# A change to a kernel

A Trainium2 kernel in raw Bass. Each change is traced through the code before it is run; then its result is given, and at the end why.

## The inputs

The reference program's inputs, by name, type and shape:

~~~text
x: float32 [6250, 64]
src: int32 [206250]
dst: int32 [206250]
edge_attr_4: float32 [206250, 4]
L0_gnn_WM: float32 [4, 128, 64]
L0_gnn_bM: float32 [4, 64]
L0_gnn_WU: float32 [4, 1216, 64]
L0_gnn_bU: float32 [4, 64]
L0_gnn_gamma_t: float32 [4, 64]
L0_gnn_beta_t: float32 [4, 64]
L0_gnn_Wmix: float32 [4, 64, 64]
L0_gnn_bmix: float32 [4, 64]
L0_gnn_gamma_o: float32 [4, 64]
L0_gnn_beta_o: float32 [4, 64]
~~~

## The kernel

This version passes the check below. Parts that the changes do not touch are left out, as marked.

~~~python
import math
from contextlib import ExitStack
import concourse.bass as bass
from concourse import mybir
F32, I32, BF16 = mybir.dt.float32, mybir.dt.int32, mybir.dt.bfloat16
ALU = mybir.AluOpType
ACT = mybir.ActivationFunctionType
AX = mybir.AxisListType
ds = bass.ds
P = 128
N = 6250
E = 206250
D = 64
LAYERS = 4
AGGS = 6
DELTA = 2.5
EPS = 1e-5
TILES = -(-N // P)
TT = TILES + 1
HALF = TT // 2
DUMMY = TILES
LAST = N - (TILES - 1) * P
FC = HALF * P
VALID = ((HALF - 1) * P + LAST, (HALF - 1) * P)
BLOCK = 550
BLOCKS = E // BLOCK
SEARCHES = TILES + 1
ROUND = 64
WIN_STEP, WIN = 16, ROUND + 16
WINDOWS = E // WIN_STEP + 1
WIN_DIRECT = (E - WIN) // WIN_STEP + 1
TAIL0 = WIN_DIRECT * WIN_STEP
TAIL_REAL = E - TAIL0
TAIL = (WINDOWS - WIN_DIRECT - 1) * WIN_STEP + WIN
GROUP, SLOTS = 7, 3
BODY = GROUP * SLOTS
ITERS = -(-(ROUND + -(-E // P)) // BODY)
COLS = ITERS * BODY
FLATC = COLS + ROUND
COUNTING = max(ROUND + 2, ITERS)
BIG_TILES = -(-(E // (ROUND + 1)) // P)
BIG_GROUP = 4
BINS = ROUND + 2
BT = BINS * TILES
SCAN_CHUNKS = 7
SCAN = BT // SCAN_CHUNKS
PAY = D + 4
HUGE = 3.0e38
WIDE = 4 * P
FULL = VALID[1] // WIDE
A_AB, A_U, A_U0, A_MIX, A_BM, A_COL = 0, 128, 704, 768, 832, 896
A_ALL = A_COL + 6
NU = 3 * AGGS // 2
W_AB, W_U0, W_MIX, W_BM, W_COL, W_U = 0, 256, 384, 512, 576, 582
W_ALL = W_U + (2 * NU + 1) * D
C_BMIX, C_GT, C_BT, C_GO, C_BO, C_BU = (W_COL + i for i in range(6))
PAIRS = [(5, 0), (1, 2), (4, 3)]
def build(nc, x, src, dst, WM, bM, WU, bU, gamma_t, beta_t, Wmix, bmix, gamma_o, beta_o, out):
    assert E == BLOCKS * BLOCK and BLOCKS <= 512
    assert BT == SCAN * SCAN_CHUNKS and SCAN <= 512 and VALID[1] == FULL * WIDE
    windows = nc.dram_tensor("windows", (WINDOWS, WIN), I32).ap()
    pos_d = nc.dram_tensor("pos_d", (TILES * P, PAY), F32).ap()
    table = nc.dram_tensor("table", (TILES * P, 2 * D), F32).ap()
    with ExitStack() as ctx:
        def sb(name, shape, dt=F32):
            return ctx.enter_context(nc.sbuf_tensor(name, shape, dt))
        def sem(name):
            return ctx.enter_context(nc.semaphore(name))
# ... lines 69 to 73 left out
        tiny = sb("tiny", [P, 1])
        epsc = sb("epsc", [P, 1])
        weights = sb("weights", [P, LAYERS + 1, A_ALL])
        W = sb("W", [P, W_ALL])
        flat = sb("flat", [P, 3, FLATC], I32)
        colo = sb("colo", [1, TT], I32)
        nid = sb("nid", [P, TILES], I32)
        rank_i = sb("rank_i", [P, TILES], I32)
        scal = sb("scal", [P, 8, TT])
        DEG, RDEN, HAS, AMP, ATT, TMP0, TMP1, LEN = (scal[:, k, :] for k in range(8))
        XP = sb("XP", [P, TILES, PAY])
        acc = sb("acc", [P, 2, TT, 2 * D])
        SS, MM = acc[:, 0, :, :], acc[:, 1, :, :]
        MS = sb("MS", [P, TT, 2 * D])
        B = sb("B", [P, TT, D])
        hT = sb("hT", [P, FC])
        HU = sb("HU", [P, TT, D])
        HUT = sb("HUT", [P, FC])
# ... lines 92 to 94 left out
        SM = sb("SM", [P, 2 * D])
        QM = sb("QM", [P, 2 * D])
        XB = sb("XB", [P, 3 * D])
        MMH = sb("MMH", [P, 2 * D])
        VS = sb("VS", [P, 2 * D])
        negid = sb("negid", [P, P])
        ident = D3[:, 0:P]
        WS = sb("WS", [P, P])
        sums_u = sb("sums_u", [P, HALF])
        sums_o = sb("sums_o", [P, FULL + 1])
        col = sb("col", [P, 16])
        Z = MS[:, :, :].rearrange("p t f -> p (t f)")[:, 0:FC]
        OT = MS[:, :, :].rearrange("p t f -> p (t f)")[:, FC:2 * FC]
        AGT = MS[:, 0:9, :].rearrange("p (c s) n -> p c (s n)", c=3)
        JUNK = HU[:, :, :].rearrange("p t f -> p (t f)")
        bank = [ctx.enter_context(nc.psum_tensor(f"bank{i}", [P, 512], F32)) for i in range(8)]
# ... lines 111 to 116 left out
        LT = sb("LT", [64, 1])
        LT2 = sb("LT2", [P, 1])
        used = [0]
        def small(n, dt=F32, rows=P):
            used[0] += n
            assert used[0] <= FC
            v = HUT[0:rows, used[0] - n:used[0]]
            return v if dt == F32 else v.bitcast(dt)
        nd = small(SEARCHES)
        ndi = small(SEARCHES, I32)
        c1 = small(SEARCHES)
        c2 = small(SEARCHES)
        blki = small(SEARCHES, I32)
        rp = small(SEARCHES)
        key = small(TILES)
        binsi = small(COUNTING, I32)
        start_i = small(TILES, I32)
        win_i = small(TILES, I32)
        offb = small(4 * TILES, I32).rearrange("p (k t) -> p k t", k=4)
        body_k = small(COUNTING)
        tail_i = small(TAIL, I32, rows=1)
        flatHU = HU[:, :, :].rearrange("p t f -> p (t f)")
# ... lines 139 to 147 left out
        flatMS = MS[:, :, :].rearrange("p t f -> p (t f)")
# ... lines 149 to 152 left out
        shrug = B[:, :, :].rearrange("p t f -> p (t f)")[:, 0:10 * BLOCK // 2].bitcast(BF16).rearrange("p (s b) -> p s b", b=BLOCK)
        onehot = flatMS[:, 4096:4096 + BT // 2].bitcast(BF16)
        before = flatMS[:, 0:BT]
        pack = acc[:, :, :, :].rearrange("p a t f -> p (a t f)")[:, 0:TT * 3 * ROUND].bitcast(I32).rearrange("p (t w) -> p t w", w=3 * ROUND)
        past = HU[:, 0:TILES, :].bitcast(I32)
        pay = XP
        names = ("passed big_reset big_mx big_mx2 big_ready big_found big_rows kb_done big_v big_next big_added ld_x ld_w ld_smp smp_done smp_ps c1_done win_st tail_ld "
                 "pool_c dve_c c2_done hot_done ps1 ps1_used ps2 rank_done pos_ld win_ld lenT lt_done colps colo_done "
                 "packed flat_done turns_done its_c sc_pos xp_act h0_done h0_ps h0_ev v a "
                 "w_now w_rest a_ps b_ps b_done tab_ready tab_sc idx_ready added cls "
                 "tile_in v_ps var_done vs_done turned agt hu_ps hut_done mean_done sq_done var_sum fold_ps "
                 "aff1 ws_done zb_done leaky mix_ps z_done ot_done aff2 r_done h_next root fin_ps fin_ev fin_sc").split()
        S = {n: sem(n) for n in names}
        gat = [sem(f"gathered{i}") for i in range(SLOTS)]
        blk_s = [sem(f"block_found{i}") for i in range(7)]
        def wait(eng, s, value):
            eng.wait_ge(S[s] if isinstance(s, str) else s, value)
            if not isinstance(value, int):
                eng.sem_inc(S["passed"])
        def chained(eng, name):
            n = [0]
            def step(ins):
                n[0] += 1
                ins.then_inc(S[name], 1)
                eng.wait_ge(S[name], n[0])
            return step
# ... lines 179 to 181 left out
        BIG_STEPS = 17
        STEPS_ALL = 8
        h3 = hT[:, :].rearrange("p (j n) -> p j n", n=P)
# ... lines 185 to 189 left out
        steps = [slice(m * WIDE, min((m + 1) * WIDE, FC)) for m in range(FULL + 1)]
        def load_offsets(dve, c0):
            _, values = nc.values_load_multi_w_load_instructions(
                flat[0:1, 2, ds(c0, GROUP)], engines=[mybir.EngineType.DVE], min_val=0, max_val=DUMMY * 2 * D,
                skip_runtime_bounds_check_because="flat holds tile numbers up to DUMMY, times 2 * D")
            return values
        @block.sync
        def _(sp):
            with nc.allow_non_contiguous_dma(reason="one sample of each block"):
                sp.dma_start(samples_i[0:1, :], bass.AP(dst.tensor, 0, [[E, 1], [BLOCK, BLOCKS]])).then_inc(S["ld_smp"], 16)
            sp.wait_ge(S["dve_c"], 1)
            full = N // TILES
            sp.dma_start(pay[0:full, :, 0:D], x[0:full * TILES, :].rearrange("(p i) f -> p i f", i=TILES)).then_inc(S["ld_x"], 16)
            rest = N - full * TILES
            sp.dma_start(pay[full:full + 1, 0:rest, 0:D], x[full * TILES:N, :].rearrange("(p i) f -> p i f", p=1)).then_inc(S["ld_x"], 16)
            even = WIN_DIRECT // 16 * 16
            sp.dma_start(windows[0:even, :], bass.AP(src.tensor, 0, [[WIN_STEP, even], [1, WIN]])).then_inc(S["win_st"], 16)
            sp.dma_start(windows[even:WIN_DIRECT, :],
                         bass.AP(src.tensor, even * WIN_STEP, [[WIN_STEP, WIN_DIRECT - even], [1, WIN]])).then_inc(S["win_st"], 16)
            sp.dma_start(tail_i[0:1, 0:TAIL_REAL], src[TAIL0:E].rearrange("(p f) -> p f", p=1)).then_inc(S["tail_ld"], 16)
            sp.wait_ge(S["tail_ld"], 16)
            for i in range(WINDOWS - WIN_DIRECT):
                sp.dma_start(windows[WIN_DIRECT + i:WIN_DIRECT + i + 1, :],
                             tail_i[0:1, i * WIN_STEP:i * WIN_STEP + WIN]).then_inc(S["win_st"], 16)
            sp.wait_ge(S["sc_pos"], 16 * TILES)
            sp.dma_start(XP[:, :, :], pos_d.rearrange("(t p) f -> p t f", p=P)).then_inc(S["pos_ld"], 16)
            sp.wait_ge(S["fin_sc"], 16 * TILES)
        @block.scalar
        def _(act):
            act.wait_ge(S["dve_c"], 1)
            for h in range(2):
                r = slice(64 * h, 64 * h + 64)
                w = weights[r, 0:LAYERS, :]
                act.dma_start(w[:, :, A_AB:A_AB + 64], WM[:, 0:64, :].rearrange("l k n -> k l n")).then_inc(S["ld_w"], 16)
                act.dma_start(w[:, :, A_AB + 64:A_AB + 128], WM[:, 64:128, :].rearrange("l k n -> k l n")).then_inc(S["ld_w"], 16)
                act.dma_start(w[:, :, A_U0:A_U0 + 64], WU[:, 0:64, :].rearrange("l k n -> k l n")).then_inc(S["ld_w"], 16)
                act.dma_start(w[:, :, A_MIX:A_MIX + 64], Wmix.rearrange("l k n -> k l n")).then_inc(S["ld_w"], 16)
                for c, pair in enumerate(PAIRS):
                    for s in range(3):
                        k0 = 64 + s * AGGS * D + pair[h] * D
                        o = A_U + c * 192 + s * 64
                        act.dma_start(w[:, :, o:o + 64], WU[:, k0:k0 + D, :].rearrange("l k n -> k l n")).then_inc(S["ld_w"], 16)
                with nc.allow_non_contiguous_dma(reason="one value per partition"):
                    for o, v in ((C_BMIX, bmix), (C_GT, gamma_t), (C_BT, beta_t), (C_GO, gamma_o), (C_BO, beta_o), (C_BU, bU)):
                        act.dma_start(w[:, :, A_COL - W_COL + o:A_COL - W_COL + o + 1], v.rearrange("l (k n) -> k l n", n=1)).then_inc(S["ld_w"], 16)
            act.dma_start(weights[:, 0:LAYERS, A_BM:A_BM + D], bass.AP(bM.tensor, 0, [[0, P], [D, LAYERS], [1, D]])).then_inc(S["ld_w"], 16)
            act.wait_ge(S["win_ld"], 1)
            nc.scalar.activation(TMP1, DEG, ACT.Ln, bias=onesf[:, 0:1]).then_inc(S["a"], 1)
            act.wait_ge(S["h0_done"], 1)
            nc.scalar.activation(c1[:, 0:TILES], c2[:, 0:TILES], ACT.Sqrt, bias=epsc[:, :], scale=1.0 / D).then_inc(S["a"], 1)
            for j in range(HALF):
                act.wait_ge(S["h0_ps"], j + 1)
                ins = nc.scalar.copy(hT[:, j * P:(j + 1) * P], bank[2 + j % 2][:, 0:P]).then_inc(S["h0_ev"], 1)
                if j % 4 == 3 or j == HALF - 1:
                    act.wait_ge(S["h0_ev"], j + 1)
                    act.sem_inc(S["h_next"])
            act.wait_ge(S["turns_done"], 1)
            with act.Fori(0, TT) as t:
                o = act.value_load(colo[0:1, ds(t, 1)], min_val=0, max_val=COLS)
                wait(act, "packed", t + 1)
                wait(act, "flat_done", t + 1)
                nc.scalar.copy(flat[:, :, ds(o, ROUND)],
                               pack[:, ds(t, 1), :].rearrange("p t (k j) -> p (t k) j", k=3)).then_inc(S["flat_done"], 1)
            its = act.value_load(turns[0:1, 0:1], min_val=1, max_val=ITERS)
            with act.Fori(0, LAYERS) as l:
                for m in range(FULL + 1):
                    t0, n = 8 * m, min(8, TT - 8 * m)
                    wait(act, "a_ps", l * (FULL + 1) + m + 1)
                    a3 = bank[5 + m % 2][:, 0:n * D].rearrange("p (t f) -> p t f", f=D)
                    nc.scalar.copy(MS[:, t0:t0 + n, 0:D], a3)
                    nc.scalar.activation(MS[:, t0:t0 + n, D:2 * D], a3, ACT.Square).then_inc(S["tab_ready"], 1)
                def tile(t):
                    k = l * TILES + t
                    at = ds(t, 1)
                    flat2 = lambda v: v[:, at, :].rearrange("p t f -> p (t f)")
                    end = act.value_load(colo[0:1, ds(t + 1, 1)], min_val=0, max_val=COLS)
                    wait(act, "added", l * its * BODY + end + 1)
                    s, q, b = sums[:, ds(t * (2 * D), D)], sums[:, ds(t * (2 * D) + D, D)], flat2(B)
                    nc.scalar.mul(QM[:, 0:D], q, RDEN[:, at])
                    nc.scalar.activation(QM[:, D:2 * D], s, ACT.Square, scale=RDEN[:, at])
                    nc.scalar.mul(XB[:, 0:D], b, DEG[:, at])
                    nc.scalar.mul(XB[:, D:2 * D], b, HAS[:, at])
                    nc.scalar.mul(XB[:, 2 * D:3 * D], b, HAS[:, at])
                    nc.scalar.mul(MMH[:, :], flat2(MM), HAS[:, at])
                    nc.scalar.mul(D3[:, P:2 * P], ident, AMP[:, at])
                    nc.scalar.mul(D3[:, 2 * P:3 * P], ident, ATT[:, at])
                    nc.scalar.copy(SM[:, 0:D], s)
                    nc.scalar.mul(SM[:, D:2 * D], s, RDEN[:, at]).then_inc(S["tile_in"], 1)
                    wait(act, "v_ps", k + 1)
                    nc.scalar.activation(VS[:, 0:D], bank[0][:, 0:D], ACT.Relu).then_inc(S["var_done"], 1)
                    wait(act, "var_done", k + 1)
                    nc.scalar.activation(VS[:, D:2 * D], VS[:, 0:D], ACT.Sqrt, bias=tiny[:, :]).then_inc(S["vs_done"], 1)
                    for c in range(3):
                        wait(act, "turned", 3 * k + c + 1)
                        nc.scalar.copy(AGT[:, c, :], bank[1 + c][:, 0:3 * P]).then_inc(S["agt"], 1)
# ... lines 285 to 295 left out
                def norm(n, src, scale2):
                    wait(act, "mean_done", l * 2 + n + 1)
                    nc.scalar.activation(JUNK[:, 0:VALID[1]], src[:, 0:VALID[1]], ACT.Square, bias=c_nmu,
                                         accum_out=c_sq[:, 0:1])
                    nc.scalar.activation(JUNK[0:64, rest], src[0:64, rest], ACT.Square, bias=c_nmu[0:64, :],
                                         accum_out=c_sq[0:64, 1:2]).then_inc(S["sq_done"], 1)
                    wait(act, "var_sum", l * 2 + n + 1)
                    nc.scalar.activation(c_std, c_var, ACT.Sqrt, bias=epsc[:, :], scale=scale2 / N).then_inc(S["root"], 1)
# ... lines 304 to 313 left out
        def _(pool):
# ... lines 315 to 338 left out
            for t in range(TILES):
                nc.gpsimd.indirect_dma_start(pack[:, t, 0:WIN], None, windows,
                                             bass.IndirectOffsetOnAxis(ap=win_i[:, t:t + 1], axis=0)).then_inc(blk_s[t // 7], 16)
            pool.wait_ge(S["turns_done"], 1)
            more = pool.value_load(extra[0:1, 0:1], min_val=0, max_val=E // ROUND)
            its = pool.value_load(turns[0:1, 0:1], min_val=1, max_val=ITERS)
            with pool.Fori(0, LAYERS) as l:
                for t in range(TILES):
                    if t % 8 == 0:
                        wait(pool, "tab_ready", l * (FULL + 1) + t // 8 + 1)
                    nc.gpsimd.indirect_dma_start(table, bass.IndirectOffsetOnAxis(ap=nid[:, t:t + 1], axis=0),
                                                 MS[:, t, :], None).then_inc(S["tab_sc"], 16)
                wait(pool, "tab_sc", l * (16 * TILES) + 16 * TILES)
# ... lines 352 to 364 left out
                            nc.gpsimd.inc_swdge_sem([S["big_found"], S["big_rows"]], [16, 16 * ROUND], mode="sub")
                            pool.sem_inc(S["big_reset"])
                    pool.sem_inc(S["passed"])
# ... lines 368 to 379 left out
        def _(dve):
            step = chained(dve, "v")
            def take_next_table_weights(l):
                now = weights[:, l:l + 1, :] if isinstance(l, int) else weights[:, ds(l, 1), :]
                now = now.rearrange("p l w -> p (l w)")
                for h in range(2):
                    r = slice(64 * h, 64 * h + 64)
                    nc.vector.tensor_copy(W[r, W_AB + 64 * h:W_AB + 64 * h + 64], now[r, A_AB:A_AB + D])
                    nc.vector.tensor_copy(W[r, W_AB + P + 64 * h:W_AB + P + 64 * h + 64], now[r, A_AB + D:A_AB + 2 * D])
                nc.vector.tensor_copy(W[:, W_BM:W_BM + D], now[:, A_BM:A_BM + D]).then_inc(S["w_now"], 1)
            nc.vector.memset(onesf[:, :], 1.0)
            nc.vector.memset(ones_bf[:, :], 1.0)
            nc.vector.memset(tiny[:, :], 1e-30)
            nc.vector.memset(epsc[:, :], EPS)
            nc.vector.memset(tail_i[0:1, :], 0)
            nc.vector.memset(W[:, :], 0.0)
            nc.vector.memset(sums_u[:, :], 0.0)
            nc.vector.memset(sums_o[:, :], 0.0)
            nc.vector.memset(col[:, :], 0.0)
            nc.vector.memset(scal[:, :, :], 0.0)
            nc.vector.memset(flat[:, 0:2, :], 0)
            nc.vector.memset(flat[:, 2, :], DUMMY * 2 * D)
            nc.vector.memset(pack[:, DUMMY, 0:2 * ROUND], 0)
            nc.vector.memset(weights[:, LAYERS, :], 0.0)
            nc.vector.memset(pay[96:128, :, :], 0.0).then_inc(S["dve_c"], 1)
            dve.wait_ge(S["dve_c"], 1)
            nc.vector.nop().then_inc(S["flat_done"], 1)
            nc.vector.nop().then_inc(S["big_added"], 1)
            nc.vector.nop().then_inc(S["added"], 1)
            nc.vector.nop().then_inc(S["hut_done"], 1)
            dve.wait_ge(S["ld_smp"], 16)
            nc.vector.tensor_copy(samples[0:1, :], samples_i[0:1, :]).then_inc(S["smp_done"], 1)
            dve.wait_ge(S["pool_c"], 6)
            nc.vector.tensor_copy(binsf[:, :], binsi[:, :])
            nc.vector.tensor_scalar(below_bf[:, :], junk[:, 0:P], -1.0, None, ALU.mult)
            step(nc.vector.tensor_copy(nd[:, :], ndi[:, :]))
            nc.vector.tensor_scalar(negid[:, :], ident, -1.0, None, ALU.mult)
# ... lines 417 to 420 left out
            dve.wait_ge(S["smp_ps"], 1)
            for i in range(SEARCHES):
                ins = nc.vector.tensor_scalar(shrug[:, i % 10, 0:BLOCKS], bank[7][:, 0:BLOCKS], nd[:, i:i + 1], 0.0,
                                              ALU.is_lt, ALU.add, accum_out=c1[:, i:i + 1])
                if i % 10 == 9:
                    step(ins)
                    r = slice(i - 9, i + 1)
                    step(nc.vector.tensor_scalar(c1[:, r], c1[:, r], -1.0, 0.0, ALU.add, ALU.max))
                    nc.vector.tensor_copy(blki[:, r], c1[:, r]).then_inc(S["c1_done"], 1)
# ... lines 430 to 461 left out
            nc.vector.tensor_copy(rank_i[:, :], c2[:, 0:TILES]).then_inc(S["rank_done"], 1)
            dve.wait_ge(S["pos_ld"], 16)
            XC = XP[:, :, :].rearrange("p t f -> p f t")
            nc.vector.tensor_copy(DEG[:, 0:TILES], XC[:, D + 2, :])
# ... lines 466 to 471 left out
            x3 = XP[:, :, 0:D]
            h0 = B[:, 0:TILES, :]
            b3 = [P, TILES, D]
            mean, dev = c1[:, 0:TILES], c2[:, 0:TILES]
            sq3 = flatMS[:, 0:TILES * D].rearrange("p (t f) -> p t f", f=D)
            nc.vector.memset(B[:, TILES, :], 0.0)
            step(nc.vector.tensor_reduce(mean, x3, AX.X, ALU.add))
            step(nc.vector.tensor_scalar(mean, mean, 1.0 / D, None, ALU.mult))
            step(nc.vector.tensor_tensor(h0, x3, mean.unsqueeze(2).to_broadcast(b3), ALU.subtract))
            step(nc.vector.tensor_tensor(sq3, h0, h0, ALU.mult))
            nc.vector.tensor_reduce(dev, sq3, AX.X, ALU.add).then_inc(S["h0_done"], 1)
            dve.wait_ge(S["ld_w"], 16 * (2 * (4 + NU + 6) + 1))
            take_next_table_weights(0)
            dve.wait_ge(S["lenT"], 1)
            nc.vector.tensor_reduce(LT[0:TILES, :], bank[0][0:TILES, 0:P], AX.X, ALU.max).then_inc(S["lt_done"], 1)
            nc.vector.tensor_reduce(LT2[:, :], DEG, AX.X, ALU.max).then_inc(S["big_mx"], 1)
            dve.wait_ge(S["a"], 2)
            step(nc.vector.reciprocal(rp[:, 0:TILES], mean))
            step(nc.vector.tensor_tensor(h0, h0, rp[:, 0:TILES].unsqueeze(2).to_broadcast(b3), ALU.mult))
            nc.vector.tensor_scalar(B[:, :, :], B[:, :, :], 0.0, None, ALU.max).then_inc(S["h0_done"], 1)
            dve.wait_ge(S["big_mx2"], 1)
            step(nc.vector.tensor_reduce(LT2[0:1, :], bank[0][0:1, P:2 * P], AX.X, ALU.max))
            step(nc.vector.tensor_scalar(extra[0:1, :], LT2[0:1, :], -1.0, 0.0, ALU.add, ALU.max))
# ... lines 495 to 501 left out
            nc.vector.tensor_copy(turns[0:1, :], turns_f[0:1, :]).then_inc(S["turns_done"], 1)
# ... lines 503 to 527 left out
            nc.vector.tensor_copy(idx[:, :], flat[:, 0, 0:BODY]).then_inc(S["idx_ready"], SLOTS)
# ... lines 529 to 535 left out
                        def step(ins):
                            count[0] += 1
                            ins.then_inc(S["big_v"], 1)
                            wait(dve, "big_v", n * BIG_STEPS + count[0])
# ... lines 540 to 565 left out
                            nc.vector.tensor_copy(big_idx, nxt[:, ds(q * BIG_GROUP, BIG_GROUP)]).then_inc(S["big_next"], 1)
# ... lines 567 to 576 left out
                    nc.vector.tensor_scalar(kb[:, :], kb[:, :], float(ROUND), None, ALU.add).then_inc(S["kb_done"], 1)
# ... lines 578 to 581 left out
                def step(ins):
                    n_step[0] += 1
                    ins.then_inc(S["cls"], 1)
                    wait(dve, "cls", l * STEPS_ALL + n_step[0])
# ... lines 586 to 597 left out
                nc.vector.tensor_copy(W[:, W_COL:W_U], now[:, A_COL:A_ALL]).then_inc(S["w_rest"], 1)
# ... lines 599 to 620 left out
                def norm(n, parts, scale2, gam, bet):
                    wait(dve, "fold_ps", l * 5 + 2 * n + 1 + (n > 0))
                    step(nc.vector.tensor_reduce(c_sum, bank[7][:, 0:parts], AX.X, ALU.add))
                    nc.vector.tensor_scalar(c_nmu, c_sum, -1.0 / N, None, ALU.mult).then_inc(S["mean_done"], 1)
                    wait(dve, "fold_ps", l * 5 + 2 * n + 2 + (n > 0))
                    nc.vector.tensor_reduce(c_var, bank[7][:, 0:2], AX.X, ALU.add).then_inc(S["var_sum"], 1)
                    wait(dve, "root", l * 2 + n + 1)
                    step(nc.vector.reciprocal(c_rstd, c_std))
                    step(nc.vector.tensor_scalar(c_scale, c_rstd, W[:, gam:gam + 1], math.sqrt(scale2), ALU.mult, ALU.mult))
                    return nc.vector.scalar_tensor_tensor(c_bias, c_nmu, c_scale, W[:, bet:bet + 1], ALU.mult, ALU.add)
# ... lines 631 to 653 left out
                    nc.vector.tensor_tensor(hT[:, r], OT[:, r], hT[:, r], ALU.add).then_inc(S["h_next"], 1)
# ... lines 655 to 661 left out
        def _(pe):
            pe.wait_ge(S["smp_done"], 1)
            pe.wait_ge(S["dve_c"], 1)
            nc.tensor.matmul(bank[7][:, 0:BLOCKS], onesf[0:1, 0:P], samples[0:1, :], start=True, stop=True).then_inc(S["smp_ps"], 1)
            pe.wait_ge(S["hot_done"], 1)
            for k in range(SCAN_CHUNKS):
                nc.tensor.matmul(bank[k][:, 0:SCAN], ones_bf[:, :], onehot[:, k * SCAN:(k + 1) * SCAN],
                                 start=True, stop=True).then_inc(S["ps1"], 1)
            for k in range(SCAN_CHUNKS):
                pe.wait_ge(S["ps1_used"], k + 1)
                nc.tensor.matmul(bank[k][:, 0:SCAN], below_bf[:, :], onehot[:, k * SCAN:(k + 1) * SCAN],
                                 start=True, stop=True).then_inc(S["ps2"], 1)
            pe.wait_ge(S["win_ld"], 1)
            nc.tensor.transpose(bank[0][0:TILES, 0:P], LEN[:, 0:TILES], ident).then_inc(S["lenT"], 1)
            pe.wait_ge(S["lt_done"], 1)
            nc.tensor.matmul(bank[1][0:1, 0:TT], LT[0:TILES, :], prefix[0:TILES, :], start=True, stop=True).then_inc(S["colps"], 1)
            pe.wait_ge(S["big_mx"], 1)
            nc.tensor.transpose(bank[0][0:1, P:2 * P], LT2[:, :], ident).then_inc(S["big_mx2"], 1)
            pe.wait_ge(S["h0_done"], 2)
            for j in range(HALF):
                if j >= 2:
                    pe.wait_ge(S["h0_ev"], j - 1)
                nc.tensor.transpose(bank[2 + j % 2][:, 0:P], B[:, 2 * j:2 * j + 2, :], ident).then_inc(S["h0_ps"], 1)
            with pe.Fori(0, LAYERS) as l:
                def project(out_bank, w, ready, done):
                    for m, r in enumerate(steps):
                        if ready == "tab_ready":
                            wait(pe, "h_next", l * len(steps) + m + 1)
                        if m >= 2:
                            wait(pe, ready, l * (FULL + 1) + m - 1)
                        for j in range(r.start // P, r.stop // P):
                            o = (j % 4) * P
                            ins = nc.tensor.matmul(bank[out_bank + m % 2][:, o:o + P], h3[:, j, :], W[:, w:w + P], start=True, stop=True)
                        ins.then_inc(S[done], 1)
                wait(pe, "w_now", l + 1)
                project(5, W_AB, "tab_ready", "a_ps")
                project(1, W_AB + P, "b_done", "b_ps")
                wait(pe, "b_done", (l + 1) * (FULL + 1))
                wait(pe, "w_rest", l + 1)
                def tile(t, half, last):
                    k = l * TILES + t
                    wait(pe, "tile_in", k + 1)
                    nc.tensor.matmul(bank[0][:, 0:D], ident, QM[:, 0:D], start=True, stop=False)
                    nc.tensor.matmul(bank[0][:, 0:D], negid[:, :], QM[:, D:2 * D], start=False, stop=True).then_inc(S["v_ps"], 1)
                    nc.tensor.matmul(bank[1][:, 0:3 * P], SM[:, :], D3[:, :], start=True, stop=False)
                    nc.tensor.matmul(bank[1][:, 0:3 * P], XB[:, 0:2 * D], D3[:, :], start=False, stop=True).then_inc(S["turned"], 1)
                    nc.tensor.matmul(bank[2][:, 0:3 * P], MMH[:, :], D3[:, :], start=True, stop=False)
                    nc.tensor.matmul(bank[2][:, 0:3 * P], XB[:, D:3 * D], D3[:, :], start=False, stop=True).then_inc(S["turned"], 1)
                    wait(pe, "vs_done", k + 1)
                    nc.tensor.matmul(bank[3][:, 0:3 * P], VS[:, :], D3[:, :], start=True, stop=True).then_inc(S["turned"], 1)
                    for c in range(3):
                        wait(pe, "agt", 3 * k + c + 1)
                        for i in range(3):
                            w = W_U + (2 * (3 * c + i) + (1 - half)) * D
                            ins = nc.tensor.matmul(bank[4][:, 0:P], W[:, w:w + P], AGT[:, c, i * P:(i + 1) * P],
                                                   start=False, stop=last and c == 2 and i == 2)
                    if last:
                        ins.then_inc(S["hu_ps"], 1)
                def own(j):
                    nc.tensor.matmul(bank[4][:, 0:P], W[:, W_U0:W_U0 + P], hT[:, ds(j * P, P)], start=True, stop=False)
# ... lines 722 to 749 left out
_INS = ["x", "src", "dst", "WM", "bM", "WU", "bU", "gamma_t", "beta_t", "Wmix", "bmix", "gamma_o", "beta_o"]
def kernel(**inputs):
# ... lines 752 to 756 left out
    for name in _INS:
        a = np.ascontiguousarray(inputs[name if name in ("x", "src", "dst") else "L0_gnn_" + name])
        arrays[f"in_{name}"] = a
        args.append(nc.dram_tensor(f"in_{name}", a.shape, mybir.dt.from_np(a.dtype), kind="ExternalInput").ap())
    out = nc.dram_tensor("out_x", (N, D), F32, kind="ExternalOutput").ap()
# ... lines 762 to 765 left out
~~~

## The check

Each version is built for the chip and then run in the instruction-level simulator with its race detector on. The run must end, and the outputs must be finite and agree with the reference within bounds. A version can fail by a data race, a semaphore race, a deadlock, NaN or inf, wrong values, a read of memory that it has not written, or a refusal by the build. The simulator fills memory that was never written with NaN and refuses most reads of bytes that still belong to an earlier tile. The race detector takes semaphore waits and drains, with what follows from them, as order. Queue order serves between TensorE's matmuls and transposes, except in the row-tile case below; on another engine it does not order a compute instruction's write after an earlier compute instruction's read, whatever the distance. It also counts as data races, when nothing orders them, two engines on one PSUM bank and 32-partition quadrant, reads included; two matmuls from different row tiles of one tiling mode into one bank and quadrant; and two Pool instructions in which different Q7 cores both read or both write the same 16 partitions, the cores being counted from each operand's start partition. A wait on an engine's compute instruction covers its earlier compute instructions. Most reads of SBUF or PSUM bytes last written under another tensor's name are refused, padding included.

## Change 1, to the kernel above

~~~diff
--- before.py
+++ after.py
@@ -128,6 +128,7 @@
         c2 = small(SEARCHES)
         blki = small(SEARCHES, I32)
         rp = small(SEARCHES)
+        ndh = small(SEARCHES)
         key = small(TILES)
         binsi = small(COUNTING, I32)
         start_i = small(TILES, I32)
@@ -150,16 +151,18 @@
         samples = flatHU[0:1, BLOCKS:2 * BLOCKS]
         found = flatMS[:, 0:7 * BLOCK].rearrange("p (s b) -> p s b", b=BLOCK).bitcast(I32)
         junk = flatMS[:, 7 * BLOCK:7 * BLOCK + P]
-        shrug = B[:, :, :].rearrange("p t f -> p (t f)")[:, 0:10 * BLOCK // 2].bitcast(BF16).rearrange("p (s b) -> p s b", b=BLOCK)
+        flatB = B[:, :, :].rearrange("p t f -> p (t f)")
+        shrug = flatB[:, 0:10 * BLOCK // 2].bitcast(BF16).rearrange("p (s b) -> p s b", b=BLOCK)
+        signs = flatB[:, 5 * BLOCK:5 * BLOCK + BLOCKS].bitcast(BF16).rearrange("p (s b) -> p s b", s=2)
         onehot = flatMS[:, 4096:4096 + BT // 2].bitcast(BF16)
         before = flatMS[:, 0:BT]
         pack = acc[:, :, :, :].rearrange("p a t f -> p (a t f)")[:, 0:TT * 3 * ROUND].bitcast(I32).rearrange("p (t w) -> p t w", w=3 * ROUND)
         past = HU[:, 0:TILES, :].bitcast(I32)
         pay = XP
-        names = ("passed big_reset big_mx big_mx2 big_ready big_found big_rows kb_done big_v big_next big_added ld_x ld_w ld_smp smp_done smp_ps c1_done win_st tail_ld "
+        names = ("passed big_reset big_mx big_mx2 big_ready big_found big_rows kb_done big_v big_next big_added ld_x ld_w ld_smp smp_done smp_ps ndh_done c1_ps c1_done win_st tail_ld "
                  "pool_c dve_c c2_done hot_done ps1 ps1_used ps2 rank_done pos_ld win_ld lenT lt_done colps colo_done "
                  "packed flat_done turns_done its_c sc_pos xp_act h0_done h0_ps h0_ev v a "
-                 "w_now w_rest a_ps b_ps b_done tab_ready tab_sc idx_ready added cls "
+                 "w_now w_rest a_ps b_ps b_done tab_ready tab_first tab_sc idx_ready added cls "
                  "tile_in v_ps var_done vs_done turned agt hu_ps hut_done mean_done sq_done var_sum fold_ps "
                  "aff1 ws_done zb_done leaky mix_ps z_done ot_done aff2 r_done h_next root fin_ps fin_ev fin_sc").split()
         S = {n: sem(n) for n in names}
@@ -202,6 +205,23 @@
             sp.dma_start(pay[0:full, :, 0:D], x[0:full * TILES, :].rearrange("(p i) f -> p i f", i=TILES)).then_inc(S["ld_x"], 16)
             rest = N - full * TILES
             sp.dma_start(pay[full:full + 1, 0:rest, 0:D], x[full * TILES:N, :].rearrange("(p i) f -> p i f", p=1)).then_inc(S["ld_x"], 16)
+            for h in range(2):
+                r = slice(64 * h, 64 * h + 64)
+                w = weights[r, 0:LAYERS, :]
+                sp.dma_start(w[:, :, A_AB:A_AB + 64], WM[:, 0:64, :].rearrange("l k n -> k l n")).then_inc(S["ld_w"], 16)
+                sp.dma_start(w[:, :, A_AB + 64:A_AB + 128], WM[:, 64:128, :].rearrange("l k n -> k l n")).then_inc(S["ld_w"], 16)
+                sp.dma_start(w[:, :, A_U0:A_U0 + 64], WU[:, 0:64, :].rearrange("l k n -> k l n")).then_inc(S["ld_w"], 16)
+                sp.dma_start(w[:, :, A_MIX:A_MIX + 64], Wmix.rearrange("l k n -> k l n")).then_inc(S["ld_w"], 16)
+                for c, pair in enumerate(PAIRS):
+                    for s in range(3):
+                        k0 = 64 + s * AGGS * D + pair[h] * D
+                        o = A_U + c * 192 + s * 64
+                        sp.dma_start(w[:, :, o:o + 64], WU[:, k0:k0 + D, :].rearrange("l k n -> k l n")).then_inc(S["ld_w"], 16)
+                with nc.allow_non_contiguous_dma(reason="one value per partition"):
+                    for o, v in ((C_BMIX, bmix), (C_GT, gamma_t), (C_BT, beta_t), (C_GO, gamma_o), (C_BO, beta_o), (C_BU, bU)):
+                        sp.dma_start(w[:, :, A_COL - W_COL + o:A_COL - W_COL + o + 1], v.rearrange("l (k n) -> k l n", n=1)).then_inc(S["ld_w"], 16)
+            sp.dma_start(weights[:, 0:LAYERS, A_BM:A_BM + D], bass.AP(bM.tensor, 0, [[0, P], [D, LAYERS], [1, D]])).then_inc(S["ld_w"], 16)
+            sp.wait_ge(S["c2_done"], SEARCHES)
             even = WIN_DIRECT // 16 * 16
             sp.dma_start(windows[0:even, :], bass.AP(src.tensor, 0, [[WIN_STEP, even], [1, WIN]])).then_inc(S["win_st"], 16)
             sp.dma_start(windows[even:WIN_DIRECT, :],
@@ -211,38 +231,41 @@
             for i in range(WINDOWS - WIN_DIRECT):
                 sp.dma_start(windows[WIN_DIRECT + i:WIN_DIRECT + i + 1, :],
                              tail_i[0:1, i * WIN_STEP:i * WIN_STEP + WIN]).then_inc(S["win_st"], 16)
+            sp.wait_ge(S["tab_ready"], FULL + 1)
+            sp.dma_start(table.rearrange("(p i) f -> p i f", i=TILES), MS[:, 0:TILES, :]).then_inc(S["tab_first"], 16)
             sp.wait_ge(S["sc_pos"], 16 * TILES)
-            sp.dma_start(XP[:, :, :], pos_d.rearrange("(t p) f -> p t f", p=P)).then_inc(S["pos_ld"], 16)
+            sp.dma_start(XP[:, :, :], pos_d.rearrange("(p t) f -> p t f", t=TILES)).then_inc(S["pos_ld"], 16)
             sp.wait_ge(S["fin_sc"], 16 * TILES)
         @block.scalar
         def _(act):
-            act.wait_ge(S["dve_c"], 1)
-            for h in range(2):
-                r = slice(64 * h, 64 * h + 64)
-                w = weights[r, 0:LAYERS, :]
-                act.dma_start(w[:, :, A_AB:A_AB + 64], WM[:, 0:64, :].rearrange("l k n -> k l n")).then_inc(S["ld_w"], 16)
-                act.dma_start(w[:, :, A_AB + 64:A_AB + 128], WM[:, 64:128, :].rearrange("l k n -> k l n")).then_inc(S["ld_w"], 16)
-                act.dma_start(w[:, :, A_U0:A_U0 + 64], WU[:, 0:64, :].rearrange("l k n -> k l n")).then_inc(S["ld_w"], 16)
-                act.dma_start(w[:, :, A_MIX:A_MIX + 64], Wmix.rearrange("l k n -> k l n")).then_inc(S["ld_w"], 16)
-                for c, pair in enumerate(PAIRS):
-                    for s in range(3):
-                        k0 = 64 + s * AGGS * D + pair[h] * D
-                        o = A_U + c * 192 + s * 64
-                        act.dma_start(w[:, :, o:o + 64], WU[:, k0:k0 + D, :].rearrange("l k n -> k l n")).then_inc(S["ld_w"], 16)
-                with nc.allow_non_contiguous_dma(reason="one value per partition"):
-                    for o, v in ((C_BMIX, bmix), (C_GT, gamma_t), (C_BT, beta_t), (C_GO, gamma_o), (C_BO, beta_o), (C_BU, bU)):
-                        act.dma_start(w[:, :, A_COL - W_COL + o:A_COL - W_COL + o + 1], v.rearrange("l (k n) -> k l n", n=1)).then_inc(S["ld_w"], 16)
-            act.dma_start(weights[:, 0:LAYERS, A_BM:A_BM + D], bass.AP(bM.tensor, 0, [[0, P], [D, LAYERS], [1, D]])).then_inc(S["ld_w"], 16)
+            def to_features(turn):
+                act.wait_ge(S["h0_done"], 2 * turn + 1)
+                nc.scalar.activation(c1[:, 0:TILES], c2[:, 0:TILES], ACT.Sqrt, bias=epsc[:, :], scale=1.0 / D).then_inc(S["a"], 1)
+                for j in range(HALF):
+                    act.wait_ge(S["h0_ps"], turn * HALF + j + 1)
+                    nc.scalar.copy(hT[:, j * P:(j + 1) * P], bank[2 + j % 2][:, 0:P]).then_inc(S["h0_ev"], 1)
+                    if turn == 1 and (j % 4 == 3 or j == HALF - 1):
+                        act.wait_ge(S["h0_ev"], HALF + j + 1)
+                        act.sem_inc(S["h_next"])
+            def to_table(m, l):
+                t0, n = 8 * m, min(8, TT - 8 * m)
+                wait(act, "a_ps", l * (FULL + 1) + m + 1)
+                a3 = bank[5 + m % 2][:, 0:n * D].rearrange("p (t f) -> p t f", f=D)
+                nc.scalar.copy(MS[:, t0:t0 + n, 0:D], a3)
+                nc.scalar.activation(MS[:, t0:t0 + n, D:2 * D], a3, ACT.Square).then_inc(S["tab_ready"], 1)
+            act.wait_ge(S["smp_ps"], 1)
+            act.wait_ge(S["ndh_done"], 1)
+            for i in range(SEARCHES):
+                if i >= 2:
+                    act.wait_ge(S["c1_ps"], i - 1)
+                nc.scalar.activation(signs[:, i % 2, :], bank[7][:, 0:BLOCKS], ACT.Sign, bias=ndh[:, i:i + 1], scale=-1.0,
+                                     accum_out=c1[:, i:i + 1]).then_inc(S["c1_ps"], 1)
+            to_features(0)
+            for m in range(FULL + 1):
+                to_table(m, 0)
             act.wait_ge(S["win_ld"], 1)
             nc.scalar.activation(TMP1, DEG, ACT.Ln, bias=onesf[:, 0:1]).then_inc(S["a"], 1)
-            act.wait_ge(S["h0_done"], 1)
-            nc.scalar.activation(c1[:, 0:TILES], c2[:, 0:TILES], ACT.Sqrt, bias=epsc[:, :], scale=1.0 / D).then_inc(S["a"], 1)
-            for j in range(HALF):
-                act.wait_ge(S["h0_ps"], j + 1)
-                ins = nc.scalar.copy(hT[:, j * P:(j + 1) * P], bank[2 + j % 2][:, 0:P]).then_inc(S["h0_ev"], 1)
-                if j % 4 == 3 or j == HALF - 1:
-                    act.wait_ge(S["h0_ev"], j + 1)
-                    act.sem_inc(S["h_next"])
+            to_features(1)
             act.wait_ge(S["turns_done"], 1)
             with act.Fori(0, TT) as t:
                 o = act.value_load(colo[0:1, ds(t, 1)], min_val=0, max_val=COLS)
@@ -252,12 +275,9 @@
                                pack[:, ds(t, 1), :].rearrange("p t (k j) -> p (t k) j", k=3)).then_inc(S["flat_done"], 1)
             its = act.value_load(turns[0:1, 0:1], min_val=1, max_val=ITERS)
             with act.Fori(0, LAYERS) as l:
-                for m in range(FULL + 1):
-                    t0, n = 8 * m, min(8, TT - 8 * m)
-                    wait(act, "a_ps", l * (FULL + 1) + m + 1)
-                    a3 = bank[5 + m % 2][:, 0:n * D].rearrange("p (t f) -> p t f", f=D)
-                    nc.scalar.copy(MS[:, t0:t0 + n, 0:D], a3)
-                    nc.scalar.activation(MS[:, t0:t0 + n, D:2 * D], a3, ACT.Square).then_inc(S["tab_ready"], 1)
+                with act.If(l > 0):
+                    for m in range(FULL + 1):
+                        to_table(m, l)
                 def tile(t):
                     k = l * TILES + t
                     at = ds(t, 1)
@@ -342,13 +362,15 @@
             pool.wait_ge(S["turns_done"], 1)
             more = pool.value_load(extra[0:1, 0:1], min_val=0, max_val=E // ROUND)
             its = pool.value_load(turns[0:1, 0:1], min_val=1, max_val=ITERS)
+            pool.wait_ge(S["tab_first"], 16)
             with pool.Fori(0, LAYERS) as l:
-                for t in range(TILES):
-                    if t % 8 == 0:
-                        wait(pool, "tab_ready", l * (FULL + 1) + t // 8 + 1)
-                    nc.gpsimd.indirect_dma_start(table, bass.IndirectOffsetOnAxis(ap=nid[:, t:t + 1], axis=0),
-                                                 MS[:, t, :], None).then_inc(S["tab_sc"], 16)
-                wait(pool, "tab_sc", l * (16 * TILES) + 16 * TILES)
+                with pool.If(l > 0):
+                    for t in range(TILES):
+                        if t % 8 == 0:
+                            wait(pool, "tab_ready", l * (FULL + 1) + t // 8 + 1)
+                        nc.gpsimd.indirect_dma_start(table, bass.IndirectOffsetOnAxis(ap=nid[:, t:t + 1], axis=0),
+                                                     MS[:, t, :], None).then_inc(S["tab_sc"], 16)
+                    wait(pool, "tab_sc", l * (16 * TILES))
                 with pool.If(more > 0):
                     with pool.Fori(0, more) as k:
                         with pool.Fori(0, BIG_TILES) as t:
@@ -387,46 +409,66 @@
                     nc.vector.tensor_copy(W[r, W_AB + 64 * h:W_AB + 64 * h + 64], now[r, A_AB:A_AB + D])
                     nc.vector.tensor_copy(W[r, W_AB + P + 64 * h:W_AB + P + 64 * h + 64], now[r, A_AB + D:A_AB + 2 * D])
                 nc.vector.tensor_copy(W[:, W_BM:W_BM + D], now[:, A_BM:A_BM + D]).then_inc(S["w_now"], 1)
+            def clear():
+                nc.vector.memset(tiny[:, :], 1e-30)
+                nc.vector.memset(epsc[:, :], EPS)
+                nc.vector.memset(tail_i[0:1, :], 0)
+                nc.vector.memset(W[:, :], 0.0)
+                nc.vector.memset(sums_u[:, :], 0.0)
+                nc.vector.memset(sums_o[:, :], 0.0)
+                nc.vector.memset(col[:, :], 0.0)
+                nc.vector.memset(scal[:, :, :], 0.0)
+                nc.vector.memset(flat[:, 0:2, :], 0)
+                nc.vector.memset(flat[:, 2, :], DUMMY * 2 * D)
+                nc.vector.memset(pack[:, DUMMY, 0:2 * ROUND], 0)
+                step(nc.vector.memset(weights[:, LAYERS, :], 0.0))
+                nc.vector.nop().then_inc(S["flat_done"], 1)
+                nc.vector.nop().then_inc(S["big_added"], 1)
+                nc.vector.nop().then_inc(S["added"], 1)
+                nc.vector.nop().then_inc(S["hut_done"], 1)
+            def layer_norm(turn):
+                x3 = XP[:, :, 0:D]
+                h0 = B[:, 0:TILES, :]
+                b3 = [P, TILES, D]
+                mean, dev = c1[:, 0:TILES], c2[:, 0:TILES]
+                sq3 = flatMS[:, 0:TILES * D] if turn == 0 else flatHU[:, 0:TILES * D]
+                sq3 = sq3.rearrange("p (t f) -> p t f", f=D)
+                step(nc.vector.tensor_reduce(mean, x3, AX.X, ALU.add))
+                step(nc.vector.tensor_scalar(mean, mean, 1.0 / D, None, ALU.mult))
+                if turn == 0:
+                    nc.vector.memset(B[:, TILES, :], 0.0)
+                else:
+                    dve.wait_ge(S["h0_ev"], HALF)
+                step(nc.vector.tensor_tensor(h0, x3, mean.unsqueeze(2).to_broadcast(b3), ALU.subtract))
+                step(nc.vector.tensor_tensor(sq3, h0, h0, ALU.mult))
+                nc.vector.tensor_reduce(dev, sq3, AX.X, ALU.add).then_inc(S["h0_done"], 1)
+                dve.wait_ge(S["a"], 2 * turn + 1)
+                step(nc.vector.reciprocal(rp[:, 0:TILES], mean))
+                step(nc.vector.tensor_tensor(h0, h0, rp[:, 0:TILES].unsqueeze(2).to_broadcast(b3), ALU.mult))
+                nc.vector.tensor_scalar(B[:, :, :], B[:, :, :], 0.0, None, ALU.max).then_inc(S["h0_done"], 1)
             nc.vector.memset(onesf[:, :], 1.0)
             nc.vector.memset(ones_bf[:, :], 1.0)
-            nc.vector.memset(tiny[:, :], 1e-30)
-            nc.vector.memset(epsc[:, :], EPS)
-            nc.vector.memset(tail_i[0:1, :], 0)
-            nc.vector.memset(W[:, :], 0.0)
-            nc.vector.memset(sums_u[:, :], 0.0)
-            nc.vector.memset(sums_o[:, :], 0.0)
-            nc.vector.memset(col[:, :], 0.0)
-            nc.vector.memset(scal[:, :, :], 0.0)
-            nc.vector.memset(flat[:, 0:2, :], 0)
-            nc.vector.memset(flat[:, 2, :], DUMMY * 2 * D)
-            nc.vector.memset(pack[:, DUMMY, 0:2 * ROUND], 0)
-            nc.vector.memset(weights[:, LAYERS, :], 0.0)
             nc.vector.memset(pay[96:128, :, :], 0.0).then_inc(S["dve_c"], 1)
-            dve.wait_ge(S["dve_c"], 1)
-            nc.vector.nop().then_inc(S["flat_done"], 1)
-            nc.vector.nop().then_inc(S["big_added"], 1)
-            nc.vector.nop().then_inc(S["added"], 1)
-            nc.vector.nop().then_inc(S["hut_done"], 1)
             dve.wait_ge(S["ld_smp"], 16)
             nc.vector.tensor_copy(samples[0:1, :], samples_i[0:1, :]).then_inc(S["smp_done"], 1)
             dve.wait_ge(S["pool_c"], 6)
             nc.vector.tensor_copy(binsf[:, :], binsi[:, :])
             nc.vector.tensor_scalar(below_bf[:, :], junk[:, 0:P], -1.0, None, ALU.mult)
             step(nc.vector.tensor_copy(nd[:, :], ndi[:, :]))
+            nc.vector.tensor_scalar(ndh[:, :], nd[:, :], -0.5, None, ALU.add).then_inc(S["ndh_done"], 1)
             nc.vector.tensor_scalar(negid[:, :], ident, -1.0, None, ALU.mult)
             nc.vector.tensor_copy(fold[:, 0:64], ident[:, 0:64])
             step(nc.vector.tensor_copy(fold[:, 64:128], ident[:, 64:128]))
             nc.vector.tensor_tensor(fold[:, 0:64], ident[:, 0:64], ident[:, 64:128], ALU.add)
             step(nc.vector.tensor_tensor(fold[:, 64:128], ident[:, 0:64], ident[:, 64:128], ALU.add))
-            dve.wait_ge(S["smp_ps"], 1)
-            for i in range(SEARCHES):
-                ins = nc.vector.tensor_scalar(shrug[:, i % 10, 0:BLOCKS], bank[7][:, 0:BLOCKS], nd[:, i:i + 1], 0.0,
-                                              ALU.is_lt, ALU.add, accum_out=c1[:, i:i + 1])
-                if i % 10 == 9:
-                    step(ins)
-                    r = slice(i - 9, i + 1)
-                    step(nc.vector.tensor_scalar(c1[:, r], c1[:, r], -1.0, 0.0, ALU.add, ALU.max))
-                    nc.vector.tensor_copy(blki[:, r], c1[:, r]).then_inc(S["c1_done"], 1)
+            for g in range(SEARCHES // 10):
+                dve.wait_ge(S["c1_ps"], 10 * g + 10)
+                r = slice(10 * g, 10 * g + 10)
+                step(nc.vector.tensor_scalar(c1[:, r], c1[:, r], 0.5, 0.5 * BLOCKS - 1.0, ALU.mult, ALU.add))
+                step(nc.vector.tensor_scalar(c1[:, r], c1[:, r], 0.0, None, ALU.max))
+                nc.vector.tensor_copy(blki[:, r], c1[:, r]).then_inc(S["c1_done"], 1)
+                if g == 1:
+                    clear()
             for i in range(SEARCHES):
                 dve.wait_ge(blk_s[i % 7], 16 * (i // 7 + 1))
                 if i >= 10:
@@ -459,7 +501,13 @@
                 step(nc.vector.tensor_tensor(before[:, r], before[:, r], bank[k][:, 0:SCAN], ALU.add))
             step(nc.vector.tensor_tensor(before, before, onehot, ALU.mult))
             step(nc.vector.tensor_reduce(c2[:, 0:TILES], before.rearrange("p (c i) -> p i c", i=TILES), AX.X, ALU.add))
-            nc.vector.tensor_copy(rank_i[:, :], c2[:, 0:TILES]).then_inc(S["rank_done"], 1)
+            step(nc.vector.tensor_copy(rank_i[:, :], c2[:, 0:TILES]))
+            nc.vector.tensor_scalar(start_i[:, :], rank_i[:, :], P.bit_length() - 1, None, ALU.arith_shift_right)
+            step(nc.vector.tensor_scalar(win_i[:, :], rank_i[:, :], P - 1, None, ALU.bitwise_and))
+            nc.vector.scalar_tensor_tensor(rank_i[:, :], win_i[:, :], float(TILES), start_i[:, :], ALU.mult, ALU.add).then_inc(S["rank_done"], 1)
+            dve.wait_ge(S["ld_w"], 16 * (2 * (4 + NU + 6) + 1))
+            take_next_table_weights(0)
+            layer_norm(0)
             dve.wait_ge(S["pos_ld"], 16)
             XC = XP[:, :, :].rearrange("p t f -> p f t")
             nc.vector.tensor_copy(DEG[:, 0:TILES], XC[:, D + 2, :])
@@ -469,26 +517,10 @@
             for k in range(4):
                 nc.vector.tensor_scalar(offb[:, k, :], start_i[:, :], 8 >> k, None, ALU.bitwise_and)
             nc.vector.tensor_copy(nid[:, :], XC[:, D, :])
-            x3 = XP[:, :, 0:D]
-            h0 = B[:, 0:TILES, :]
-            b3 = [P, TILES, D]
-            mean, dev = c1[:, 0:TILES], c2[:, 0:TILES]
-            sq3 = flatMS[:, 0:TILES * D].rearrange("p (t f) -> p t f", f=D)
-            nc.vector.memset(B[:, TILES, :], 0.0)
-            step(nc.vector.tensor_reduce(mean, x3, AX.X, ALU.add))
-            step(nc.vector.tensor_scalar(mean, mean, 1.0 / D, None, ALU.mult))
-            step(nc.vector.tensor_tensor(h0, x3, mean.unsqueeze(2).to_broadcast(b3), ALU.subtract))
-            step(nc.vector.tensor_tensor(sq3, h0, h0, ALU.mult))
-            nc.vector.tensor_reduce(dev, sq3, AX.X, ALU.add).then_inc(S["h0_done"], 1)
-            dve.wait_ge(S["ld_w"], 16 * (2 * (4 + NU + 6) + 1))
-            take_next_table_weights(0)
+            layer_norm(1)
             dve.wait_ge(S["lenT"], 1)
             nc.vector.tensor_reduce(LT[0:TILES, :], bank[0][0:TILES, 0:P], AX.X, ALU.max).then_inc(S["lt_done"], 1)
             nc.vector.tensor_reduce(LT2[:, :], DEG, AX.X, ALU.max).then_inc(S["big_mx"], 1)
-            dve.wait_ge(S["a"], 2)
-            step(nc.vector.reciprocal(rp[:, 0:TILES], mean))
-            step(nc.vector.tensor_tensor(h0, h0, rp[:, 0:TILES].unsqueeze(2).to_broadcast(b3), ALU.mult))
-            nc.vector.tensor_scalar(B[:, :, :], B[:, :, :], 0.0, None, ALU.max).then_inc(S["h0_done"], 1)
             dve.wait_ge(S["big_mx2"], 1)
             step(nc.vector.tensor_reduce(LT2[0:1, :], bank[0][0:1, P:2 * P], AX.X, ALU.max))
             step(nc.vector.tensor_scalar(extra[0:1, :], LT2[0:1, :], -1.0, 0.0, ALU.add, ALU.max))
@@ -660,6 +692,18 @@
                                         XPx[:, 2 * j:2 * j + n, :], ALU.add).then_inc(S["fin_ev"], 1)
         @block.tensor
         def _(pe):
+            def to_features(turn):
+                pe.wait_ge(S["h0_done"], 2 * turn + 2)
+                for j in range(HALF):
+                    if turn or j >= 2:
+                        pe.wait_ge(S["h0_ev"], turn * HALF + j - 1)
+                    nc.tensor.transpose(bank[2 + j % 2][:, 0:P], B[:, 2 * j:2 * j + 2, :], ident).then_inc(S["h0_ps"], 1)
+            def project(m, out_bank, w, done):
+                r = steps[m]
+                for j in range(r.start // P, r.stop // P):
+                    o = (j % 4) * P
+                    ins = nc.tensor.matmul(bank[out_bank + m % 2][:, o:o + P], h3[:, j, :], W[:, w:w + P], start=True, stop=True)
+                ins.then_inc(S[done], 1)
             pe.wait_ge(S["smp_done"], 1)
             pe.wait_ge(S["dve_c"], 1)
             nc.tensor.matmul(bank[7][:, 0:BLOCKS], onesf[0:1, 0:P], samples[0:1, :], start=True, stop=True).then_inc(S["smp_ps"], 1)
@@ -671,31 +715,33 @@
                 pe.wait_ge(S["ps1_used"], k + 1)
                 nc.tensor.matmul(bank[k][:, 0:SCAN], below_bf[:, :], onehot[:, k * SCAN:(k + 1) * SCAN],
                                  start=True, stop=True).then_inc(S["ps2"], 1)
+            to_features(0)
+            for m, r in enumerate(steps):
+                pe.wait_ge(S["h0_ev"], r.stop // P)
+                if m >= 2:
+                    pe.wait_ge(S["tab_ready"], m - 1)
+                project(m, 5, W_AB, "a_ps")
             pe.wait_ge(S["win_ld"], 1)
             nc.tensor.transpose(bank[0][0:TILES, 0:P], LEN[:, 0:TILES], ident).then_inc(S["lenT"], 1)
             pe.wait_ge(S["lt_done"], 1)
             nc.tensor.matmul(bank[1][0:1, 0:TT], LT[0:TILES, :], prefix[0:TILES, :], start=True, stop=True).then_inc(S["colps"], 1)
             pe.wait_ge(S["big_mx"], 1)
             nc.tensor.transpose(bank[0][0:1, P:2 * P], LT2[:, :], ident).then_inc(S["big_mx2"], 1)
-            pe.wait_ge(S["h0_done"], 2)
-            for j in range(HALF):
-                if j >= 2:
-                    pe.wait_ge(S["h0_ev"], j - 1)
-                nc.tensor.transpose(bank[2 + j % 2][:, 0:P], B[:, 2 * j:2 * j + 2, :], ident).then_inc(S["h0_ps"], 1)
+            to_features(1)
+            pe.wait_ge(S["turns_done"], 1)
             with pe.Fori(0, LAYERS) as l:
-                def project(out_bank, w, ready, done):
-                    for m, r in enumerate(steps):
-                        if ready == "tab_ready":
-                            wait(pe, "h_next", l * len(steps) + m + 1)
+                wait(pe, "w_now", l + 1)
+                with pe.If(l > 0):
+                    for m in range(FULL + 1):
+                        wait(pe, "h_next", l * len(steps) + m + 1)
                         if m >= 2:
-                            wait(pe, ready, l * (FULL + 1) + m - 1)
-                        for j in range(r.start // P, r.stop // P):
-                            o = (j % 4) * P
-                            ins = nc.tensor.matmul(bank[out_bank + m % 2][:, o:o + P], h3[:, j, :], W[:, w:w + P], start=True, stop=True)
-                        ins.then_inc(S[done], 1)
-                wait(pe, "w_now", l + 1)
-                project(5, W_AB, "tab_ready", "a_ps")
-                project(1, W_AB + P, "b_done", "b_ps")
+                            wait(pe, "tab_ready", l * (FULL + 1) + m - 1)
+                        project(m, 5, W_AB, "a_ps")
+                for m in range(FULL + 1):
+                    wait(pe, "h_next", l * len(steps) + m + 1)
+                    if m >= 2:
+                        wait(pe, "b_done", l * (FULL + 1) + m - 1)
+                    project(m, 1, W_AB + P, "b_ps")
                 wait(pe, "b_done", (l + 1) * (FULL + 1))
                 wait(pe, "w_rest", l + 1)
                 def tile(t, half, last):
~~~

### Trace

1. Hunks in order.
- `ndh` (50 columns of `HUT`); `signs` in `B`; new semaphores `ndh_done`, `c1_ps`, `tab_first`.
- SP: takes the weight DMAs (`ld_w`), waits `c2_done` before `windows`, stores `MS` to `table` (`tab_first`), loads `pos_d` as `(p t)`.
- ACT: Sign counts from `bank[7]` into `c1`; `to_features` twice (banks 2/3, `hT`, `a`, `h0_ev`, `h_next`); `to_table` for layer 0 moved early, under `If(l > 0)` in the loop.
- Pool: waits `tab_first`; scatter only for l > 0; `tab_sc` target `l*16*TILES`.
- DVE: `clear()` moved later; `layer_norm` twice; `c1` rescaled; `rank_i` remapped through `start_i`, `win_i`.
- PE: `to_features` twice; early projection into banks 5/6; waits `turns_done`; loop split into a conditional A part and a B part into banks 1/2.

2. Constants: TILES 49, TT 50, HALF 25, FC 3200, FULL 6, seven `steps` whose `r.stop // P` are 4, 8, ..., 24, 25. BLOCKS 375, SEARCHES 50.

3. Sign counts. `shrug` takes floats 0..2750 of `B`, `signs` 2750..3125 of 3200: disjoint, 750 bf16 as 2 x 375. Sign(nd - 0.5 - s) is +1 for integer s < nd and -1 otherwise, so the sum is 2c - 375, and 0.5 * sum + 186.5 = c - 1, the old value. Slot `i % 2` is rewritten after `c1_ps >= i - 1`, which is activation i - 2. DVE touches columns 10g..10g+9 after `c1_ps >= 10g + 10`. `ndh` is written before `ndh_done`, which ACT waits for. ACT is the only printed reader of `bank[7]` here, behind `smp_ps`.

4. `clear()` runs at g = 1 and ends in a `step`. Is `tail_i` loaded before its memset? SP loads it after `c2_done >= 50`; the increments of `c2_done` are in left-out lines. `epsc` is read by ACT after `h0_done`, which DVE raises later. `W` is cleared before `take_next_table_weights(0)`, with steps between.

5. Rank remap. Row = (r & 127) * 49 + (r >> 7). r = 0 gives 0; r = 130 gives 2 * 49 + 1 = 99; r = 6271 gives 127 * 49 + 48 = 6271. Loading `(p t)` with t = 49 puts row 99 at p = 2, t = 1, the place the old `(t p)` load gave rank 130. The `step` on `win_i` covers the shift before `rank_i` is rewritten. The products stay below 2^24, exact in the fp32 ALU.

6. `layer_norm(0)`. `sq3` overwrites `before` after its stepped reduce; `dev` overwrites `c2` after the stepped copy into `rank_i`. The wait that orders `ld_x` before this read of `XP` is not among the printed lines. `pay[p, i]` is node 49p + i, and the table store uses `(p i)` with i = 49, so the rows agree. The `pos_ld` DMA rewrites `XP` after `tab_ready >= 7`, which follows `a_ps`, `h0_ev`, `h0_ps` and `h0_done >= 2`.

7. Semaphore counts. `a`: Sqrt 1, Ln 2, Sqrt 3; DVE waits 1 and 3. `h0_done`: 1, 2, 3, 4; ACT waits 1 and 3, PE 2 and 4. `a_ps` and `tab_ready` reach 7 before the loop, so l = 1 starts at 8, as its waits expect. `tab_sc` gains 784 per layer from l = 1, target 784 l. Is there a cycle? `layer_norm(1)` needs `h0_ev >= 25` and `a >= 3`; ACT supplies both without any PE instruction after `lenT`. DVE then gives `lt_done` and `big_mx`, and PE reaches `to_features(1)`. No printed wait is left unmet.

8. Early projection. It reads `W` without a `w_now` wait; `h0_done >= 2` comes from a later DVE instruction than the copies into `W` and covers them. It reads `hT` after `h0_ev >= r.stop // P`. Banks 5/6 were read by DVE in the scan before `h0_done`, and reuse at m >= 2 waits `tab_ready >= m - 1`. `MS` is next written on printed lines by `AGT`, behind `added`; Pool waits `tab_first` before its layer loop, and the gather lines are left out.

9. `to_features(1)`. j = 0 writes `bank[2]` after `h0_ev >= 24`, yet turn 0 last used `bank[2]` at j = 24, count 25. Is that copy covered? The early projection waited `h0_ev >= 25` at m = 6, so it is. j = 2 waits 26, the copy of j = 0; j = 24 waits 48, the copy of j = 22. The turn-1 write of `B` waits `h0_ev >= 25`, which follows all turn-0 transposes.

10. B projection at l = 0. `project(m, 1, W_AB + P, "b_ps")` writes `bank[1 + m % 2]`: m = 0 `bank[1]`, m = 1 `bank[2]`, columns 0..512, all partitions. The last transpose, j = 24, writes `bank[2][:, 0:P]`, and ACT copies it out as `h0_ev` count 50. Is that copy ordered before the m = 1 matmuls? The waits PE has passed at that point:
- `h0_ev >= 48` at most, from `to_features(1)`.
- `turns_done >= 1`: DVE raises it after `big_mx2`, which PE raises before `to_features(1)`. The highest printed DVE wait on `h0_ev` is 25. This wait serves `bank[1]` and `colps`, not the copy. A few lines ahead of the increment are left out.
- `w_now >= 1`: raised before `layer_norm(0)`.
- `h_next >= 2` for m = 1: ACT raises it at j = 7, after `h0_ev >= 33`.
- `b_done` is waited only for m >= 2.
None reaches count 50.

11. What went with the removed block? The old loop ran `project(5, W_AB, "tab_ready", "a_ps")` first, whose m = 6 waited `h_next >= 7`, raised after the last copy. That wait now stands inside `pe.If(l > 0)`, skipped at l = 0, and in the B loop only at m = 6. For l >= 1 banks 2/3 carry no feature copies. So at l = 0 the TensorE write to `bank[2]` at m = 1 and the ScalarE read of `bank[2]` for j = 24 have no order between them. The Trainium skill, "PSUM — Partial Sum Buffer", states that two engines on one bank and quadrant collide even at different columns; here the columns 0..128 overlap too, so `hT[:, 3072:3200]` could receive projection output.

12. Remaining places. `sq3` in `flatHU` for turn 1 is read by the reduce that raises `h0_done` to 3, and DVE's wait `a >= 3` follows it, so later DVE writes of `past` are ordered. Other aliases of `HU` are defined in left-out lines. Space grows by 50 columns inside `HUT` only.

13. Weighing. Counts, layouts and arithmetic close. The missing order in step 10 does not depend on the schedule, since the detector goes by waits, and it is met at the start of layer 0, before any output comparison. Wrong values would come only afterwards and only on some timings. The forecast is a data race on `bank[2]` between the ScalarE copy of j = 24 and the m = 1 matmuls of the B projection.

Verdict before the run: it fails with a data race (chance of passing: 9 in 100).

### Result

The version failed with a data race.

~~~text
PsumBankConflict: PSUM bank conflict (core 0): PE WRITE(bank2) and the earlier Activation READ(bank2) both use PSUM bank 2, partitions 0-31, and nothing orders them: the earlier instruction is Activation instruction #117 and engine PE is only synchronized with Activation instructions through #115.
Prior Instruction I-350 : ACT TensorCopy wait:S[h0_ps]>=50 out=[dt.float32@hT_set+3072:[[3200, 128], [1, 128]]] in=[dt.float32@bank2_set:[[512, 128], [1, 128]]]  update:S[h0_ev]++1
Current Instruction I-3924 :  PE Matmult out=[dt.float32@bank2_set:[[512, 128], [1, 128]]] in=[dt.float32@W_set+128:[[1798, 128], [1, 128]], dt.float32@hT_set+512:[[3200, 128], [1, 128]]] start_tensor_calc=True stop_tensor_calc=True tile_size=(128, 128) tile_position=(0, 0) 
~~~

## Trying a fix

Steps 10 and 11 found it: `I-350`, Activation #117, is the `h0_ev` count-50 copy from `bank2` into `hT` at 3072; `I-3924` is the B projection's m = 1 matmul, with PE synchronized only through #115. A PE wait for count 50 before the loop supplies the order.

~~~diff
--- before.py
+++ after.py
@@ -729,4 +729,5 @@
             nc.tensor.transpose(bank[0][0:1, P:2 * P], LT2[:, :], ident).then_inc(S["big_mx2"], 1)
             to_features(1)
+            pe.wait_ge(S["h0_ev"], 2 * HALF)
             pe.wait_ge(S["turns_done"], 1)
             with pe.Fori(0, LAYERS) as l:
~~~

`h0_ev` ends at 2 * HALF = 50, so the wait covers every feature copy before the loop touches `bank[1]` or `bank[2]`. ACT makes these copies before its own `turns_done` wait and needs only transposes PE has already issued, so no cycle arises. No space or count changes. The remaining risk is a second fault behind this one, in the layer loop or in left-out users of `HU`, `MS` and `W`; a pass is more likely than not. Chance of passing: 77 in 100.

The patched version passed the check.

The run confirms the cause and the patch cures it: the simulator's detector finds the order it asked for (not run on a chip). The wait also holds the m = 0 projection into `bank[1]`, which did not need the last copy, so a possible overlap of that projection with the last copies is given up. A wait placed just before the m = 1 matmuls at l = 0 would have kept it.

## Why change 1 failed

The rule is in the message and in the Trainium skill, "PSUM — Partial Sum Buffer": two engines on one bank and 32-partition quadrant need an order. In the passing kernel the A projection ran first, and its last trip's wait on `h_next`, raised after the last copy, protected the B projection. On a chip an overlap would raise an error and in most cases give the copy wrong data, by the same page, and overwrite columns 0..128 besides (not run).

The trace in hindsight. Step 10 decided it: it compared each wait that TensorE had passed with the count the last copy raises. Step 11 named the wait that the `If` took away. Step 4 is inexact in one point that decides nothing: the `step` is on the last memset of `clear()`, and four `nop` increments follow it.

Steps 4, 6, 8, 10 and 12 rested partly on left-out lines: the `c2_done` increments, the `ld_x` wait, the gathers, the lines before `turns_done`, the aliases of `HU`. The message settles step 10. The patched version passes, which closes the other doubts for the simulator on the paths and inputs that it ran. The trace named no second fault and none showed; its suggestion that `hT[:, 3072:3200]` could receive projection output was not observed in a run.

To carry over. When a block of an engine's loop is hoisted out or put under an `If` that skips the first trip, list the waits that leave with it. Then check, for each PSUM bank that the next block writes, that the waits that remain, directly or through a chain, still order the write after the last read or write of that bank and quadrant by another engine.
